# A change to a kernel

A Trainium2 kernel in raw Bass. Each change is traced through the code before it is run; then its result is given, and at the end why.

## The inputs

The reference program's inputs, by name, type and shape:

~~~text
x: float32 [32, 64, 128]
ctx_1024: float32 [32, 64, 128]
L0_attn_W_attn: float32 [256, 128]
L0_attn_alpha: float32 []
L0_attn_beta: float32 []
L0_attn_gamma: float32 []
L0_xattn_Wq: float32 [128, 128]
L0_xattn_bq: float32 [128]
L0_xattn_Wk: float32 [128, 128]
L0_xattn_bk: float32 [128]
L0_xattn_Wv: float32 [128, 128]
L0_xattn_bv: float32 [128]
L0_xattn_Wo: float32 [128, 128]
L0_xattn_bo: float32 [128]
L0_ffn_w1: float32 [512, 128]
L0_ffn_conv_w: float32 [512, 1, 3]
L0_ffn_conv_b: float32 [512]
L0_ffn_w2: float32 [128, 512]
L1_attn_wq: float32 [128, 128]
L1_attn_wk: float32 [128, 128]
L1_attn_wv: float32 [128, 128]
L1_attn_wo: float32 [128, 128]
L1_xattn_w_q: float32 [128, 128]
L1_xattn_b_q: float32 [128]
L1_xattn_w_k: float32 [128, 128]
L1_xattn_b_k: float32 [128]
L1_xattn_w_v: float32 [128, 128]
L1_xattn_b_v: float32 [128]
L1_xattn_w_o: float32 [128, 128]
L1_xattn_b_o: float32 [128]
L1_ffn_Wq: float32 [128, 128]
L1_ffn_bq: float32 [128]
L1_ffn_Wk: float32 [128, 128]
L1_ffn_bk: float32 [128]
L1_ffn_Wv: float32 [128, 128]
L1_ffn_bv: float32 [128]
L1_ffn_Wo: float32 [128, 128]
L1_ffn_bo: float32 [128]
L1_ffn_Wg: float32 [128, 8]
L1_ffn_bg: float32 [8]
L1_ffn_W1: float32 [8, 128, 512]
L1_ffn_b1: float32 [8, 512]
L1_ffn_W2: float32 [8, 512, 128]
L1_ffn_b2: float32 [8, 128]
~~~

## The kernel

This version passes the check below. Parts that the changes do not touch are left out, as marked.

~~~python
from contextlib import ExitStack
import concourse.bass as bass
import numpy as np
from concourse import mybir
F32 = mybir.dt.float32
F16 = mybir.dt.float16
BF16 = mybir.dt.bfloat16
ALU = mybir.AluOpType
ACT = mybir.ActivationFunctionType
AX_X = mybir.AxisListType.X
P = 128
B, S, D = 32, 64, 128
HEADS, HD = 16, 8
HIDDEN = 512
EXPERTS, ED = 8, 512
CT = 512
# ... lines 17 to 20 left out
G = 4
VW = 2 * (HD + 1)
NB = P // S
STREAMS = range(2)
TS = TILES // 2
# ... lines 26 to 49 stand in the diff
    return SPLITS.index(name) + 1
class Core:
    pass
def build(nc, ins, out):
# ... lines 54 to 61 left out
def allocate(nc, ctx):
    k = Core()
    def sb(name, shape, dt=F32):
        return ctx.enter_context(nc.sbuf_tensor(name, shape, dt))
    def bank(name, width):
        return ctx.enter_context(nc.psum_tensor(name, [P, width], F32))
    def sem(name):
        return ctx.enter_context(nc.semaphore(name))
# ... lines 70 to 75 stand in the diff
    k.w1c = sb("w1c", [P, 3, 2, HIDDEN], F16)
# ... lines 77 to 83 stand in the diff
    k.causalb = sb("causalb", [P, S], BF16)
    k.blockb = sb("blockb", [P, P], BF16)
    k.b2 = sb("b2", [EXPERTS, P])
    k.sel = sb("sel", [S, EXPERTS, P], F16)
# ... lines 88 to 90 left out
    k.scal = sb("scal", [P, 8])
    k.qs = sb("qs", [P, G, CT], F16)
# ... lines 93 to 97 left out
    k.x0 = sb("x0", [P, TILES, D])
    k.xh = sb("xh", [P, 2, CT], F16)
    k.ch = sb("ch", [P, 2, CT], F16)
    k.qh = sb("qh", [P, 2, CT], F16)
    k.kh = sb("kh", [P, 2, CT], F16)
    k.kh1 = sb("kh1", [P, 2, CT], F16)
    k.oh = sb("oh", [P, 2, CT], F16)
    k.xqh = sb("xqh", [P, 3, 2, CT], F16)
# ... lines 106 to 108 left out
    k.pt = sb("pt", [P, 2, 2, 2, PAIRS * P // 2], F16)
# ... lines 110 to 116 left out
    k.x1 = sb("x1", [P, TILES, D])
    k.x2 = sb("x2", [P, TILES, D])
    k.x6 = sb("x6", [P, TILES, D])
    k.xr = sb("xr", [P, TILES, D])
    k.st = sb("st", [P, TILES, 6])
# ... lines 122 to 127 left out
    k.gl = sb("gl", [P, TILES, EXPERTS])
    k.ge = sb("ge", [P, TILES, EXPERTS])
    k.gm = sb("gm", [P, 4, TILES])
    k.g = sb("g", [P, TILES, EXPERTS])
# ... lines 132 to 138 stand in the diff
    k.pS, k.pT, k.pG, k.pZ, k.pY = bank("pS", 1024), bank("pT", 1024), bank("pG", 1024), bank("pZ", 512), bank("pY", 512)
    k.w_in = sem("w_in")
    k.w_made = sem("w_made")
    k.w_pool = sem("w_pool")
    k.w_act = sem("w_act")
# ... lines 144 to 146 left out
    k.base_a = sem("base_a")
# ... lines 148 to 151 left out
    k.h_hi = sem("h_hi")
    k.h_lo_v = sem("h_lo_v")
    k.h_lo_p = sem("h_lo_p")
# ... lines 155 to 160 left out
    k.m_ln_aggr = sem("m_ln_aggr")
    k.m_ln_pool = sem("m_ln_pool")
    k.m_ln_rstd = sem("m_ln_rstd")
# ... lines 164 to 173 stand in the diff
    k.stack_k2 = sems("stack_k2")
    k.bank_filled = sems("bank_filled")
    k.hi_done = sems("hi_done")
    k.lo_done = sems("lo_done")
    k.values_hi = sems("values_hi")
    k.values_lo = sems("values_lo")
    k.scores = sems("scores")
# ... lines 181 to 192 left out
    k.base_done = sems("base_done")
# ... lines 194 to 233 left out
def shared_buffers(nc, k):
# ... lines 235 to 237 left out
    k.x3 = k.x5 = k.x1
    k.x4 = k.x2
    k.ot = k.z
    k.xa, k.base, k.xq = k.xb, k.om, k.om
    k.th, k.hid, k.hq = ([t[:, s, i, :] for s in STREAMS] for t, i in ((k.sx, 0), (k.sx, 1), (k.pr, 0)))
    k.hqb = [k.pt[:, s, 0, 0, :].bitcast(BF16) for s in STREAMS]
# ... lines 244 to 252 stand in the diff
    def const(name):
        o, n = CONSTS[name]
        return k.consts[:, o:o + n]
# ... lines 256 to 261 left out
    def w(name):
        i = WEIGHTS.index(name)
        return k.wp[:, 0, i * P:(i + 1) * P], k.wp[:, 1, i * P:(i + 1) * P]
    k.const, k.row, k.col, k.w = const, row, col, w
def prologue(nc, k, ins):
    with ExitStack() as ctx:
# ... lines 268 to 274 stand in the diff
        t1, t2 = k.sx[:, 1, 0, :], k.sx[:, 1, 1, :]
        u1, u2, u3 = k.pr[:, 0, 0, :], k.pr[:, 0, 1, :], k.r[:, 1, :]
        cb = k.z[0:1].rearrange("p t d -> p (t d)")
        ws = k.am[:].rearrange("p a b -> p (a b)")
        seltmp = k.pr[0:S, 1, :, :].rearrange("p a b -> p (a b)")
        with nc.Block() as block:
            @block.sync
            def _(sp):
                sp.dma_start(st_w1, ins["w1c"]).then_inc(k.w_in, 16)
                sp.dma_start(st_w2, ins["w2c"]).then_inc(k.w_in, 16)
                sp.dma_start(k.rows[:], ins["rows"].partition_broadcast(P)).then_inc(k.w_in, 16)
                for j in range(3):
                    sp.dma_start(conv[j], ins["conv"][j * HIDDEN:(j + 1) * HIDDEN].partition_broadcast(P)
                                 ).then_inc(k.w_in, 16)
                sp.dma_start(cb, ins["convb"]).then_inc(k.w_in, 16)
                sp.dma_start(k.consts[:], ins["consts"]).then_inc(k.w_in, 16)
                sp.dma_start(k.cols[:], ins["cols"]).then_inc(k.w_in, 16)
# ... lines 292 to 304 stand in the diff
            @block.gpsimd
            def _(pool):
                pool.memset(k.onesf[:], 1.0).then_inc(k.w_pool, 1)
# ... lines 308 to 311 left out
                pool.memset(k.xqh[:], 0.0).then_inc(k.w_pool, 1)
# ... lines 313 to 315 left out
                for n, v in enumerate(k.vb):
                    pool.memset(v[0:S, :, :, HD:HD + 1], 1.0).then_inc(k.w_pool, 1)
                    pool.memset(v[S:P, :, :, VW - 1:VW], 1.0).then_inc(k.w_pool, 1)
            @block.vector
            def _(dve):
                done = [0]
                def step(ins_):
# ... lines 323 to 329 stand in the diff
                step(nc.vector.tensor_copy(k.causalb[:], k.const("causal")))
# ... lines 331 to 336 stand in the diff
                step(nc.vector.tensor_tensor(k.convb[32:33, :], cb, k.convb[0:1, :], ALU.subtract))
                step(nc.vector.tensor_reduce(ws[:, 0:1], st_w1, AX_X, ALU.add, apply_absolute_value=True))
                step(nc.vector.tensor_reduce(ws[:, 1:2], st_w2, AX_X, ALU.add, apply_absolute_value=True))
# ... lines 340 to 344 left out
                for i, (src, t) in enumerate(((st_w1, t1), (st_w2, t2))):
# ... lines 346 to 350 left out
                    else:
                        step(nc.vector.tensor_scalar(k.w2q[:].rearrange("p b m -> p (b m)"), t, 1.0, None, ALU.min))
                for j, u in enumerate((u1, u2, u3)):
# ... lines 354 to 360 stand in the diff
                    step(nc.vector.memset(t[:].rearrange("p g j t -> p (g j t)").bitcast(F32), 0.0))
# ... lines 362 to 368 stand in the diff
    scale_sha = float(D) ** -0.5
    pY = k.pY[:]
    def toks(ap, s):
        return ap[..., s * ST:(s + 1) * ST]
    def own(s):
        return slice(s * TS, (s + 1) * TS)
    def tiles(ap):
        return ap.rearrange("p (t m) -> p t m", m=P)
    def flat(ap):
        return ap.rearrange("p a b -> p (a b)")
    def bank_s(s):
        return k.pS[:, 512 * s:512 * s + 512]
    def bank_t(s):
# ... lines 382 to 404 stand in the diff
        return bank, dst[:, 0, s * ST:(s + 1) * ST], dst[:, 1, s * ST:(s + 1) * ST], bias
    def up_bank(u):
        return (k.pZ[:], bank_s(0), bank_s(1))[u % 3]
# ... lines 408 to 412 left out
    with nc.Block() as block:
        @block.sync
        def _(sp):
            for s in STREAMS:
                sp.dma_start(k.xT[s], ins["xT"][:, bass.ds(chunk * CT + s * ST, ST)]).then_inc(k.in_xT[s], 16)
                sp.dma_start(k.cT[s], ins["cT"][:, bass.ds(chunk * CT + s * ST, ST)]).then_inc(k.in_cT[s], 16)
            for s in STREAMS:
                src = at(xs_d, chunk)[:, SEQS * s:SEQS * s + SEQS]
# ... lines 421 to 437 stand in the diff
                for twin in range(2):
                    sp.dma_start(dst[twin], toks(hl[:], s)).then_inc(spread[s], 16)
                sp.wait_ge(spread[s], 32)
# ... lines 441 to 457 stand in the diff
        @block.tensor
        def _(pe):
            ident = k.const("ident")
            def mm(o, a, b, start, stop):
                return nc.tensor.matmul(o, a, b, start=start, stop=stop)
            def mm3(o, a, b, start=True, stop=True):
                mm(o, a[0], b[0], start, False)
                mm(o, a[0], b[1], False, False)
                return mm(o, a[1], b[0], False, stop)
            def hl(t, s, i=None):
                lo = s * ST + (i or 0) * P
                n = ST if i is None else P
# ... lines 470 to 475 stand in the diff
                last.then_inc(k.bank_filled[s], 1)
            def transpose_tiles(src, bank, s):
                for i in range(TS):
                    last = nc.tensor.transpose(tiles(bank)[:, i, :], src[:, i, :], ident)
                last.then_inc(k.bank_filled[s], 1)
            def values(n, bank, s):
                for b in range(SEQS):
                    tok = slice(s * ST + b * S, s * ST + (b + 1) * S)
                    for h in range(2):
                        wv = [w.rearrange("p (a h d) -> p h a d", a=PAIRS, h=2)[:, h] for w in k.w(f"v{n}")]
                        last = mm3(bank[S * h:S * h + S, b * S:(b + 1) * S], (k.ch[:, 0, tok], k.ch[:, 1, tok]), wv)
                last.then_inc(k.bank_filled[s], 1)
            def scores(m, s, i):
# ... lines 489 to 493 left out
                for b in range(NB):
                    lo = s * ST + t * P + b * S
                    for g in range(2):
                        last = nc.tensor.matmul(bank_s(s)[S * b:S * b + S, 256 * g:256 * g + 256],
# ... lines 498 to 500 left out
            def transpose_probs(m, s, i):
# ... lines 502 to 505 left out
                for p in range(PAIRS // 2):
                    last = nc.tensor.transpose(bank_t(s)[:, p * P:(p + 1) * P], k.pr[:, s, n % 2, p * P:(p + 1) * P],
                                               ident)
                last.then_inc(k.probs_T[s], 1)
            def attend(m, s, i):
# ... lines 511 to 514 left out
                for b in range(NB):
                    for p in range(PAIRS // 2):
# ... lines 517 to 521 left out
                        last = nc.tensor.matmul(o[:, 0:VW], k.pt[:, s, n % 2, 1, tok], v[:, 0:VW],
                                                start=False, stop=True, skip_group_check=True)
                last.then_inc(k.attended[s], 1)
            def multi_head(m, stack_k):
# ... lines 526 to 532 stand in the diff
                            scores(m, s, i)
                    for s in STREAMS:
                        if 1 <= i <= STEPS:
# ... lines 536 to 539 left out
            def single_head_scores(n, s):
                pe.wait_ge(k.lo_done[s], split(f"sk{n}"))
                bank = bank_s(s)[:, 0:ST]
                mm(bank, k.identb[:], k.blockb[:, None, :].to_broadcast([P, TS, P]), True, True)
                for i in range(TS):
                    q, key = hl(k.qh, s, i), hl(k.kh, s, i)
                    for a, b in ((0, 0), (0, 1), (1, 0)):
                        last = nc.tensor.matmul(tiles(bank)[:, i, :], q[a], key[b], start=False, stop=(a == 1),
                                                skip_group_check=True)
                last.then_inc(k.bank_filled[s], 1)
# ... lines 550 to 552 left out
            def single_head_attend(n, s):
                pe.wait_ge(k.lo_done[s], split(f"sp{n}"))
                for i in range(TS):
                    last = mm3(tiles(bank_g(s)[:, 0:ST])[:, i, :], hl(k.vh, s, i), hl(k.pth, s, i))
                last.then_inc(k.bank_filled[s], 1)
            def single_head_out(n, s, wo):
                pe.wait_ge(k.lo_done[s], split(f"so{n}"))
# ... lines 560 to 582 stand in the diff
            for s in STREAMS:
                pe.wait_ge(k.ln_done[s], TS)
# ... lines 585 to 593 stand in the diff
                transpose_tiles(k.om[:, own(s)], bank_g(s)[:, 0:ST], s)
            for s in STREAMS:
                pe.wait_ge(k.lo_done[s], split("o1"))
                project_tiles(k.w("o1"), k.oh, bank_t(s)[:, 0:ST], s)
# ... lines 598 to 600 left out
            def conv(s, i):
# ... lines 602 to 604 left out
                for tap in range(3):
                    wt = [k.w1c[:, tap, c, :] for c in (0, 1)]
                    last = mm3(bank_s(s), hl(k.xqh[:, tap], s, i), wt, start=False, stop=(tap == 2))
                last.then_inc(k.conv_done[s], 1)
            def down_ternary(s, i):
# ... lines 610 to 613 left out
                for b in range(HB):
                    last = nc.tensor.transpose(hb[:, b * P:(b + 1) * P], k.hqb[s][:, b * P:(b + 1) * P], k.identb[:])
# ... lines 616 to 619 left out
                for b in range(HB):
                    last = mm(bank_g(s)[:, i * P:(i + 1) * P], k.hqT[s][:, b, :], k.w2q[:, b, :], b == 0, b == HB - 1)
# ... lines 622 to 640 left out
                project_tiles(k.w("rv"), k.xh, bank_g(s)[:, 0:ST], s)
# ... lines 642 to 647 left out
            for s in STREAMS:
                single_head_out(0, s, "ro")
            for s in STREAMS:
                pe.wait_ge(k.ln_done[s], 4 * TS)
# ... lines 652 to 660 stand in the diff
                transpose_tiles(k.om[:, own(s)], bank_g(s)[:, 0:ST], s)
            for s in STREAMS:
                pe.wait_ge(k.lo_done[s], split("o2"))
                project_tiles(k.w("o2"), k.oh, bank_t(s)[:, 0:ST], s)
# ... lines 665 to 667 left out
            for s in STREAMS:
                pe.wait_ge(k.lo_done[s], split("x5"))
                project("fq", k.xh, bank_s(s)[:, 0:ST], s)
                project("fk", k.xh, bank_t(s)[:, 0:ST], s)
                project_tiles(k.w("fv"), k.xh, bank_g(s)[:, 0:ST], s)
# ... lines 673 to 683 left out
            for s in STREAMS:
                pe.wait_ge(k.lo_done[s], split("x6"))
                for i in range(TS):
                    last = mm3(bank_t(s)[:, i * EXPERTS:(i + 1) * EXPERTS], hl(k.x6h, s, i),
                               (k.wg[:, 0, :], k.wg[:, 1, :]))
                last.then_inc(k.bank_filled[s], 1)
            def up(e, j):
# ... lines 691 to 699 left out
                cols = slice((EB * e + j) * P, (EB * e + j + 1) * P)
                mm3(up_bank(u), (k.w1e[:, 0, cols], k.w1e[:, 1, cols]), (k.x6h[:, 0, :], k.x6h[:, 1, :])
                    ).then_inc(k.up_done, 1)
            def gates_T(s):
                pe.wait_ge(k.gate_v[s], 6)
                for i in range(TS):
                    last = nc.tensor.transpose(bank_g(s)[0:EXPERTS, i * P:(i + 1) * P], k.g[:, s * TS + i, :], ident)
                last.then_inc(k.bank_filled[s], 1)
            def down(e):
# ... lines 709 to 714 left out
                for j in range(EB):
                    cols = slice((EB * e + j) * P, (EB * e + j + 1) * P)
                    h = k.hh[:, e % 2, j, :, :]
                    last = mm3(pY, (k.w2e[:, 0, cols], k.w2e[:, 1, cols]), (h[:, 0, :], h[:, 1, :]),
# ... lines 719 to 734 left out
            for t in range(TILES):
                last = nc.tensor.transpose(tiles(pY)[:, t, :], k.acc[:, t * P:(t + 1) * P], ident)
            last.then_inc(k.y_T, 1)
        @block.scalar
        def _(act):
            def hi(name, s):
                bank, dst, _, bias = split_of(name, s)
                act.wait_ge(k.bank_filled[s], filled(name))
                if bias is None:
                    i = nc.scalar.copy(dst, bank)
                else:
                    i = nc.scalar.activation(dst, bank, ACT.Identity, bias=k.col(bias))
                i.then_inc(k.hi_done[s], 1)
# ... lines 748 to 753 stand in the diff
                    c = h * (HD + 1)
                    nc.scalar.copy(o[S * h:S * h + S, :, c:c + HD], src).then_inc(k.values_hi[s], 1)
            def probs_hi(m, s, i):
# ... lines 757 to 760 left out
                nc.scalar.copy(k.pt[:, s, n % 2, 0, :], bank_t(s)).then_inc(k.probs_hi[s], 1)
# ... lines 762 to 786 left out
            def single_head(n):
                for s in STREAMS:
                    act.wait_ge(k.s_shift[s], n + 1)
                    nc.scalar.activation(flat(k.sp[s]), flat(k.ssx[s]), ACT.Exp, scale=scale_sha).then_inc(k.s_exp[s], 1)
                hi_both(f"sp{n}")
                hi_both(f"so{n}")
            for s in STREAMS:
                act.wait_ge(k.in_xT[s], 16)
                nc.scalar.copy(k.xh[:, 0, s * ST:(s + 1) * ST], k.xT[s]).then_inc(k.hi_done[s], 1)
# ... lines 796 to 819 stand in the diff
            def hidden_int(s, i):
                act.wait_ge(k.h_magic[s], i + 1)
                if i:
                    act.wait_ge(k.h_T[s], i)
                nc.scalar.activation(k.hqb[s], k.hq[s], ACT.Identity, bias=k.scal[:, 2:3]).then_inc(k.h_int[s], 1)
            def tanh(s, i):
                act.wait_ge(k.conv_done[s], i + 1)
                nc.scalar.activation(k.th[s], bank_s(s), ACT.Tanh).then_inc(k.tanh_done[s], 1)
            def hidden_T(s, i):
# ... lines 829 to 831 left out
                nc.scalar.copy(flat(k.hqT[s]), bank_t(s)[:, 0:256].bitcast(BF16)).then_inc(k.h_copied[s], 1)
# ... lines 833 to 843 left out
            for s in STREAMS:
                act.wait_ge(k.rope_done[s], 1)
                nc.scalar.copy(k.qh[:, 0, s * ST:(s + 1) * ST], k.rc[s]).then_inc(k.hi_done[s], 1)
            for s in STREAMS:
                act.wait_ge(k.rope_done[s], 2)
                act.wait_ge(k.stack_k2[s], 64)
                nc.scalar.copy(k.kh[:, 0, s * ST:(s + 1) * ST], k.rc[s]).then_inc(k.hi_done[s], 1)
# ... lines 851 to 857 stand in the diff
            for s in STREAMS:
                hi("sq1", s)
                hi("sk1", s)
                act.wait_ge(k.v_biased[s], 1)
                nc.scalar.copy(k.vh[:, 0, s * ST:(s + 1) * ST], k.ra[s]).then_inc(k.hi_done[s], 1)
            single_head(1)
            hi_both("x6")
            for s in STREAMS:
                act.wait_ge(k.gate_v[s], 3)
                nc.scalar.activation(flat(k.ge[:, own(s)]), flat(k.gl[:, own(s)]), ACT.Exp).then_inc(k.gate_e[s], 1)
            def relu(e, j):
                u, n = (EB + 1) * e + j, EB * e + j
                act.wait_ge(k.up_done, u + 1)
                if j == EB:
                    if e > 1:
# ... lines 873 to 882 stand in the diff
                    if (e, j) == (0, EB):
                        for s in STREAMS:
                            src = bank_g(s)[0:EXPERTS, 0:ST]
                            act.wait_ge(k.bank_filled[s], filled("gt"))
                            nc.scalar.copy(k.gT[:, s * ST:(s + 1) * ST], src).then_inc(k.gT_f32[s], 1)
                            nc.scalar.copy(k.gTh[0:EXPERTS, s * ST:(s + 1) * ST], src).then_inc(k.gT_hi[s], 1)
                    relu(e, j)
        @block.vector
        def _(dve):
            V = nc.vector
            def lo(name, s):
                bank, h, l, bias = split_of(name, s)
                dve.wait_ge(k.hi_done[s], split(name))
# ... lines 896 to 899 left out
                i.then_inc(k.lo_done[s], 1)
            def lo_both(name):
                for s in STREAMS:
                    lo(name, s)
            def lo_of(t, src, name, s):
# ... lines 905 to 910 stand in the diff
                for h, src in enumerate(values_of(m, s)):
                    c, rows = h * (HD + 1), slice(S * h, S * h + S)
                    V.tensor_tensor(o[rows, :, VW + c:VW + c + HD], src, o[rows, :, c:c + HD],
                                    ALU.subtract).then_inc(k.values_lo[s], 1)
            def row_max(m, s, i):
                n = STEPS * m + i
                dve.wait_ge(k.scores[s], n + 1)
# ... lines 918 to 943 left out
            def out_norm(m, s, t):
# ... lines 945 to 948 left out
                dst = k.osum[:, s, :] if m == 0 else k.om[:, s * TS + t, :]
# ... lines 950 to 996 left out
            def single_head(n, dst, base):
# ... lines 998 to 1009 left out
                for s in STREAMS:
                    dve.wait_ge(k.s_max[s], 2 * n + 2)
                    V.reciprocal(k.sm[:, 2, own(s)], k.sm[:, 1, own(s)]).then_inc(k.s_recip[s], 1)
                lo_both(f"sp{n}")
                lo_both(f"so{n}")
                for s in STREAMS:
                    dve.wait_ge(k.bank_filled[s], filled(f"sy{n}"))
# ... lines 1017 to 1019 left out
                    for i in range(TS):
                        t = s * TS + i
                        V.scalar_tensor_tensor(dst[:, t, :], tiles(bank_t(s)[:, 0:ST])[:, i, :], k.sm[:, 2, t:t + 1],
                                               base[:, t, :], ALU.mult, ALU.add).then_inc(k.z_done[s], 1)
            for s in STREAMS:
# ... lines 1025 to 1049 stand in the diff
            layernorm(1, k.x2, lambda s: (k.z_done[s], 1))
            for s in STREAMS:
                dve.wait_ge(k.ln_done[s], 2 * TS)
# ... lines 1053 to 1058 left out
            for s in STREAMS:
                dve.wait_ge(k.q_scale[s], 1)
                V.reciprocal(k.am[:, 2, own(s)], k.am[:, 1, own(s)]).then_inc(k.q_scale[s], 1)
# ... lines 1062 to 1124 left out
            for n, name in enumerate(("rqs", "rks")):
                cos = k.const("cos")[:, None, :].to_broadcast([P, SEQS, S])
                sin = k.const("sin")[:, None, :].to_broadcast([P, SEQS, S])
                for s in STREAMS:
                    bank = (bank_s, bank_t)[n](s)
# ... lines 1130 to 1132 left out
                    V.tensor_tensor(by_seq(k.ra[s]), by_seq(bank[:, 0:ST]), cos, ALU.mult).then_inc(k.rope_a[s], 1)
                    V.tensor_tensor(by_seq(k.rb[s]), by_seq(bank[:, ST:2 * ST]), sin, ALU.mult).then_inc(k.rope_a[s], 1)
                for s in STREAMS:
                    dve.wait_ge(k.rope_a[s], 2 * n + 2)
                    if n:
                        dve.wait_ge(k.lo_done[s], split("sq0"))
                    V.tensor_tensor(k.rc[s], k.ra[s], k.rb[s], ALU.add).then_inc(k.rope_done[s], 1)
                for s in STREAMS:
                    dve.wait_ge(k.rope_done[s], n + 1)
                    lo_of((k.qh, k.kh)[n], k.rc[s], ("sq0", "sk0")[n], s)
            lo_both("sv0")
# ... lines 1144 to 1150 stand in the diff
            layernorm(4, k.x5, lambda s: (k.z_done[s], 2 + 2 * TS))
            lo_both("x5")
            for s in STREAMS:
                lo("sq1", s)
                lo("sk1", s)
                dve.wait_ge(k.bank_filled[s], filled("sv1"))
                V.tensor_tensor(tiles(k.ra[s]), tiles(bank_g(s)[:, 0:ST]),
                                k.row("fv")[:, None, :].to_broadcast([P, TS, D]), ALU.add).then_inc(k.v_biased[s], 1)
# ... lines 1159 to 1183 left out
            def weigh(e):
                dve.wait_ge(k.down_e, e + 1)
                dve.wait_ge(k.up_read, (EB + 1) * (e + 1))
                if e:
                    dve.wait_ge(k.acc_done, e)
                V.tensor_tensor(k.ym[:], pY, k.gB[:, e % 2, :], ALU.mult).then_inc(k.y_scaled, 1)
            for n in range(EXPERTS * EB):
                e, j = n // EB, n % EB
# ... lines 1192 to 1201 stand in the diff
                        src = bank_g(s)[0:EXPERTS, 0:ST]
                        dve.wait_ge(k.gT_hi[s], 1)
                        V.tensor_tensor(k.gTh[32:32 + EXPERTS, s * ST:(s + 1) * ST], src,
                                        k.gTh[0:EXPERTS, s * ST:(s + 1) * ST], ALU.subtract).then_inc(k.gT_lo[s], 1)
# ... lines 1206 to 1213 left out
            V.tensor_tensor(flat(k.ot[:]), pY, flat(k.xr[:]), ALU.add).then_inc(k.m_sum, 1)
# ... lines 1215 to 1225 left out
        def _(pool):
            Q = nc.gpsimd
# ... lines 1228 to 1249 left out
            for s in STREAMS:
                pool.wait_ge(k.z_done[s], 2 + 3 * TS)
                Q.tensor_tensor(k.xr[:, own(s)], k.x5[:, own(s)], k.x6[:, own(s)], ALU.add).then_inc(k.xr_done[s], 1)
            def add_up(e):
# ... lines 1254 to 1256 left out
                else:
                    pool.wait_ge(k.acc_init, 1)
                Q.tensor_tensor(k.acc[:], k.acc[:], k.ym[:], ALU.add).then_inc(k.acc_done, 1)
# ... lines 1260 to 1266 stand in the diff
            add_up(EXPERTS - 1)
            pool.wait_ge(k.m_ln_aggr, TILES)
            Q.tensor_scalar(k.ve[:], k.mv[:, :, 1], EPS, None, ALU.add).then_inc(k.m_ln_pool, 1)
            pool.wait_ge(k.m_ln_pool, 1)
            Q.tensor_tensor(k.rstd[:], k.ve[:], k.half[:], ALU.pow).then_inc(k.m_ln_rstd, 1)
def _constants():
# ... lines 1273 to 1280 left out
    inv = (1.0 / np.float32(10000.0) ** (np.arange(0, D, 2, dtype=np.float32) / np.float32(D))).astype(np.float32)
    ang = np.outer(np.arange(S, dtype=np.float32), inv).astype(np.float32)
    c[:, 448:512] = np.repeat(np.cos(ang).T, 2, axis=0)
# ... lines 1284 to 1289 stand in the diff
    return c, sel.reshape(S, EXPERTS * P)
def kernel(**inputs):
    from concourse import bacc
    from concourse.bass_utils import run_bass_kernel_spmd
    a = {n: np.asarray(v) for n, v in inputs.items()}
# ... lines 1295 to 1308 stand in the diff
        "x": a["x"].reshape(B * S, D),
# ... lines 1310 to 1315 stand in the diff
        "w1c": t(a["L0_ffn_w1"]),
# ... lines 1317 to 1322 stand in the diff
                                a["L0_attn_gamma"].reshape(1)]),
        "conv": t(a["L0_ffn_conv_w"].reshape(HIDDEN, 3)).reshape(-1),
        "b2": a["L1_ffn_b2"],
# ... lines 1326 to 1329 left out
    in_map, ins = {}, {}
    for name, v in arrays.items():
        v = np.ascontiguousarray(v)
        in_map[f"in_{name}"] = v
        ins[name] = nc.dram_tensor(f"in_{name}", v.shape, F32, kind="ExternalInput").ap()
# ... lines 1335 to 1338 left out
~~~

## The check

Each version is built for the chip and then run in the instruction-level simulator with its race detector on. The run must end, and the outputs must be finite and agree with the reference within bounds. A version can fail by a data race, a semaphore race, a deadlock, NaN or inf, wrong values, a read of memory that it has not written, or a refusal by the build. The simulator fills memory that was never written with NaN and refuses most reads of bytes that still belong to an earlier tile.

## Change 1, to the kernel above

~~~diff
--- before.py
+++ after.py
@@ -26,24 +26,27 @@
 ST = CT // 2
 SEQS = CB // 2
 STEPS = 2 * TS
+RB = 2
 EB = ED // P
 HB = HIDDEN // P
 MAGIC = 12582912.0
 NEG = -1.0e30
 EPS = 1e-5
-WEIGHTS = ["q0", "k0", "q1", "k1", "v1", "o1", "rq", "rk", "rqs", "rks", "rv", "ro",
-           "q2", "k2", "v2", "o2", "fq", "fk", "fv", "fo"]
-COLS = ["q1", "k1", "v1", "q2", "k2", "v2", "fq", "fk"]
+WEIGHTS = ["k0", "k1", "v1", "o1", "rq", "rk", "rqs", "rks", "rv", "ro",
+           "k2", "v2", "o2", "fq", "fk", "fv", "fo"]
+ATTENTIONS = 3
+COLS = ["k1", "v1", "k2", "v2", "fq", "fk"]
+QCOL, B1COL = len(COLS), len(COLS) + 2 * G
 ROWS = {"o1": (0, 128), "o2": (128, 128), "fo": (256, 128), "fv": (384, 128), "bg": (512, 8), "abg": (520, 3)}
 NROW = 523
 CONSTS = {"ident": (0, 128), "mean": (128, 128), "causal": (256, 64), "block": (320, 128),
-          "cos": (448, 64), "sin": (512, 64)}
-NCONST = 576
-FILLS = ["q0", "k0", "k1", "v1", "v2", "mc", "k2", "x1", "q1", "o1", "y1", "xq", "x3",
+          "cos": (448, 64), "sin": (512, 64), "is_lo": (576, 1)}
+NCONST = 577
+FILLS = ["k0", "k1", "mc", "v1", "v2", "q0", "k2", "x1", "q1", "o1", "y1", "xq", "x3",
          "rq", "rqs", "rk", "rks", "sv0", "ss0", "sp0", "so0", "sy0", "x4",
          "q2", "o2", "y2", "x5", "sq1", "sk1", "sv1", "ss1", "sp1", "so1", "sy1", "x6", "gl", "gt"]
-SPLITS = ["x", "c", "q0", "k0", "k1", "k2", "x1", "q1", "o1", "xq", "x3", "sq0", "sk0", "sv0", "sp0",
-          "so0", "x4", "q2", "o2", "x5", "sq1", "sk1", "sv1", "sp1", "so1", "x6"]
+SPLITS = ["x", "c", "k0", "k1", "k2", "x1", "o1", "xq", "x3", "sq0", "sk0", "sv0", "sp0",
+          "so0", "x4", "o2", "x5", "sq1", "sk1", "sv1", "sp1", "so1", "x6"]
 def filled(name):
     return FILLS.index(name) + 1
 def split(name):
@@ -70,6 +73,7 @@
     def sems(name):
         return [sem(f"{name}{s}") for s in STREAMS]
     k.wp = sb("wp", [P, 2, len(WEIGHTS) * P], F16)
+    k.wq = sb("wq", [P, 2, ATTENTIONS * G * P], F16)
     k.wg = sb("wg", [P, 2, EXPERTS], F16)
     k.w1e = sb("w1e", [P, 2, EXPERTS * ED], F16)
     k.w2e = sb("w2e", [P, 2, EXPERTS * EB * P], F16)
@@ -77,7 +81,8 @@
     k.w2q = sb("w2q", [P, HB, P], BF16)
     k.convb = sb("convb", [S, HIDDEN], F16)
     k.c2 = sb("c2", [P, 1])
-    k.cols = sb("cols", [P, len(COLS) + EXPERTS * EB])
+    k.cols = sb("cols", [P, B1COL + EXPERTS * EB])
+    k.qcol_lo = sb("qcol_lo", [P, 2 * G])
     k.rows = sb("rows", [P, NROW])
     k.consts = sb("consts", [P, NCONST])
     k.identb = sb("identb", [P, P], BF16)
@@ -132,7 +137,7 @@
     k.gT = sb("gT", [EXPERTS, CT])
     k.gTh = sb("gTh", [S, CT], F16)
     k.gB = sb("gB", [P, 2, CT])
-    k.r = sb("r", [P, 4, CT])
+    k.r = sb("r", [P, RB, CT])
     k.hh = sb("hh", [P, 2, EB, 2, CT], F16)
     k.ym = sb("ym", [P, CT])
     k.acc = sb("acc", [P, CT])
@@ -164,10 +169,10 @@
     k.in_xdup = sems("in_xdup")
     k.in_xT = sems("in_xT")
     k.in_cT = sems("in_cT")
-    k.spread_q = sems("spread_q")
     k.spread_k0 = sems("spread_k0")
     k.spread_k1 = sems("spread_k1")
     k.spread_k2 = sems("spread_k2")
+    k.q_masked = sems("q_masked")
     k.stack_q = sems("stack_q")
     k.stack_k0 = sems("stack_k0")
     k.stack_k1 = sems("stack_k1")
@@ -244,9 +249,9 @@
     k.hqT = [k.pt[:, s, 0, 1, :].bitcast(BF16).rearrange("p (b m) -> p b m", b=HB) for s in STREAMS]
     k.ra, k.rb, k.rc = ([t[:, s, 1, a:a + ST] for s in STREAMS] for t, a in ((k.pr, 0), (k.pr, ST), (k.sx, 0)))
     k.xT, k.cT = k.ra, k.rb
+    k.q_lo = [k.pt[:, s, 0].rearrange("p l (g t) -> p (l g) t", t=ST) for s in STREAMS]
     k.xdup = [k.sx[:, s, 0, :].rearrange("p (b d) -> p b d", d=D) for s in STREAMS]
     k.ssx, k.sp = ([t[:, s, 0, 0:ST].rearrange("p (t m) -> p t m", m=P) for s in STREAMS] for t in (k.sx, k.pr))
-    k.q_scratch = [nc.dram_tensor(f"q_scratch{s}", (4 * P, ST), F16, kind="Internal").ap() for s in STREAMS]
     k.k_scratch = [[nc.dram_tensor(f"k_scratch{n}{s}", (4 * P, ST), F16, kind="Internal").ap() for s in STREAMS]
                    for n in range(3)]
 def named_parts(k):
@@ -268,7 +273,8 @@
         st_w1e = k.ks0[:].rearrange("p g j t -> p (g j t)").bitcast(F32)
         st_w2e = k.ks1[:].rearrange("p g j t -> p (g j t)").bitcast(F32)
         st = k.hh[:].rearrange("p q b l t -> p (q b l t)").bitcast(F32)
-        st_wp, st_wg = st[:, 0:len(WEIGHTS) * P], st[:, 3072:3072 + EXPERTS]
+        nwp, nwq = len(WEIGHTS) * P, ATTENTIONS * G * P
+        st_wp, st_wq, st_wg = st[:, 0:nwp], st[:, nwp:nwp + nwq], st[:, nwp + nwq:nwp + nwq + EXPERTS]
         conv = [k.gB[:, 0, :], k.gB[:, 1, :], k.r[:, 0, :]]
         st_w1 = k.sx[:, 0, 0, :]
         st_w2 = k.sx[:, 0, 1, :]
@@ -292,13 +298,15 @@
                 sp.dma_start(k.b2[:], ins["b2"]).then_inc(k.w_in, 16)
                 sp.dma_start(seltmp, ins["sel"]).then_inc(k.w_in, 16)
                 sp.dma_start(st_wg, ins["wg"]).then_inc(k.w_in, 16)
+                sp.dma_start(st_wq, ins["wq"]).then_inc(k.w_in, 16)
                 sp.dma_start(st_wp, ins["wp"]).then_inc(k.w_in, 16)
                 sp.dma_start(st_w1e, ins["w1e"]).then_inc(k.w_in, 16)
                 sp.dma_start(st_w2e, ins["w2e"]).then_inc(k.w_in, 16)
             @block.scalar
             def _(act):
-                act.wait_ge(k.w_in, 16 * 15)
+                act.wait_ge(k.w_in, 16 * 16)
                 nc.scalar.copy(k.wp[:, 0, :], st_wp).then_inc(k.w_act, 1)
+                nc.scalar.copy(k.wq[:, 0, :], st_wq).then_inc(k.w_act, 1)
                 nc.scalar.copy(k.wg[:, 0, :], st_wg).then_inc(k.w_act, 1)
                 nc.scalar.copy(k.w1e[:, 0, :], st_w1e).then_inc(k.w_act, 1)
                 nc.scalar.copy(k.w2e[:, 0, :], st_w2e).then_inc(k.w_act, 1)
@@ -323,7 +331,7 @@
                     ins_.then_inc(k.w_made, 1)
                     done[0] += 1
                     dve.wait_ge(k.w_made, done[0])
-                dve.wait_ge(k.w_in, 16 * 15)
+                dve.wait_ge(k.w_in, 16 * 16)
                 step(nc.vector.tensor_scalar(k.scal[:, 0:1], k.row("abg")[:, 0:1], 1.0, None, ALU.add))
                 step(nc.vector.tensor_scalar(k.scal[:, 1:2], k.row("abg")[:, 2:3], -1.0, None, ALU.mult))
                 step(nc.vector.tensor_copy(k.identb[:], k.const("ident")))
@@ -331,6 +339,8 @@
                 step(nc.vector.tensor_copy(k.blockb[:], k.const("block")))
                 step(nc.vector.memset(k.scal[:, 2:3], -MAGIC))
                 step(nc.vector.tensor_copy(k.sel[:].rearrange("p e m -> p (e m)"), seltmp))
+                for g in range(2 * G):
+                    step(nc.vector.tensor_tensor(k.qcol_lo[:, g:g + 1], k.cols[:, QCOL + g:QCOL + g + 1], k.const("is_lo"), ALU.mult))
                 dve.wait_ge(k.w_pool, 15)
                 step(nc.vector.tensor_scalar(cb, cb, 0.5, None, ALU.mult))
                 step(nc.vector.tensor_copy(k.convb[0:1, :], cb))
@@ -354,7 +364,7 @@
                     step(nc.vector.tensor_tensor(u, t1, conv[j], ALU.mult))
                     step(nc.vector.tensor_copy(k.w1c[:, j, 0, :], u))
                     step(nc.vector.tensor_tensor(k.w1c[:, j, 1, :], u, k.w1c[:, j, 0, :], ALU.subtract))
-                for n, (full, hl) in enumerate(((st_wp, k.wp), (st_wg, k.wg), (st_w1e, k.w1e), (st_w2e, k.w2e))):
+                for n, (full, hl) in enumerate(((st_wp, k.wp), (st_wq, k.wq), (st_wg, k.wg), (st_w1e, k.w1e), (st_w2e, k.w2e))):
                     dve.wait_ge(k.w_act, n + 1)
                     step(nc.vector.tensor_tensor(hl[:, 1, :], full, hl[:, 0, :], ALU.subtract))
                 for t in k.ks[0:2]:
@@ -362,7 +372,7 @@
             @block.tensor
             def _(pe):
                 pe.wait_ge(k.w_pool, 2)
-                pe.wait_ge(k.w_made, 12)
+                pe.wait_ge(k.w_made, 12 + 2 * G)
                 nc.tensor.matmul(k.pG[:, 0:2], k.onesf[:], ws[:, 0:2], start=True, stop=True).then_inc(k.w_pe, 1)
 def chunk_block(nc, k, ins, out, chunk):
     scale_mha = float(HD) ** -0.5
@@ -382,23 +392,25 @@
         return k.pT[:, 512 * s:512 * s + 512]
     def bank_g(s):
         return k.pG[:, 512 * s:512 * s + 512]
+    def stacked_bank(s, g):
+        return (bank_s(s), bank_t(s))[g // 2][:, g % 2 * ST:g % 2 * ST + ST]
     def attended_view(s):
         return bank_g(s)[:, 0:PAIRS * 2 * VW].rearrange("p (a l h d) -> p a l h d", a=PAIRS, l=2, h=2)
     def values_of(m, s):
         if m == 0:
             return [k.xdup[s][S * h:S * h + S].rearrange("p b (a h d) -> p (b a) h d", a=PAIRS, h=2)[:, :, h]
                     for h in range(2)]
-        bank = (bank_s(s), bank_t(s))[m - 1]
-        return [bank[S * h:S * h + S, 0:ST].rearrange("p (c d) -> p c d", d=HD) for h in range(2)]
+        bank = bank_g(s)[:, (m - 1) * ST:m * ST]
+        return [bank[S * h:S * h + S].rearrange("p (c d) -> p c d", d=HD) for h in range(2)]
     def values_buffer(m, s):
         return k.vb[m][:, SEQS * s:SEQS * s + SEQS].rearrange("p b a w -> p (b a) w")
     def split_of(name, s):
         S_, T_, G_ = bank_s(s)[:, 0:ST], bank_t(s)[:, 0:ST], bank_g(s)[:, 0:ST]
         bank, dst, bias = {
-            "q0": (S_, k.qh, None), "k0": (T_, k.kh, None), "k1": (G_, k.kh1, "k1"), "k2": (T_, k.kh, "k2"),
-            "x1": (G_, k.xh, None), "q1": (S_, k.qh, "q1"), "o1": (G_, k.oh, "v1"), "xq": (G_, k.xqh[:, 1], None),
+            "k0": (S_, k.kh, None), "k1": (bank_s(s)[:, ST:2 * ST], k.kh1, "k1"), "k2": (T_, k.kh, "k2"),
+            "x1": (G_, k.xh, None), "o1": (G_, k.oh, "v1"), "xq": (G_, k.xqh[:, 1], None),
             "x3": (G_, k.xh, None), "sv0": (G_, k.vh, None), "sp0": (T_, k.pth, None), "so0": (G_, k.oh, None),
-            "x4": (G_, k.xh, None), "q2": (S_, k.qh, "q2"), "o2": (G_, k.oh, "v2"), "x5": (G_, k.xh, None),
+            "x4": (G_, k.xh, None), "o2": (G_, k.oh, "v2"), "x5": (G_, k.xh, None),
             "sq1": (S_, k.qh, "fq"), "sk1": (T_, k.kh, "fk"), "sp1": (T_, k.pth, None), "so1": (G_, k.oh, None),
             "x6": (G_, k.x6h, None),
         }[name]
@@ -421,17 +433,6 @@
                 sp.dma_start(k.xdup[s][0:S], src).then_inc(k.in_xdup[s], 16)
                 sp.dma_start(k.xdup[s][S:P], src).then_inc(k.in_xdup[s], 16)
             sp.dma_start(k.x0[:], at(x0_d, chunk)).then_inc(k.in_x, 16)
-            def stack_queries(n, s):
-                sp.wait_ge(k.lo_done[s], split(f"q{n}"))
-                dst = k.q_scratch[s].rearrange("(d a b) t -> a d b t", a=2, b=2)
-                for part in range(2):
-                    src = toks(k.qh[:, part], s)[:, None, :].to_broadcast([P, 2, ST])
-                    sp.dma_start(dst[part], src).then_inc(k.spread_q[s], 16)
-                if n:
-                    sp.wait_ge(k.scores[s], STEPS * n)
-                sp.wait_ge(k.spread_q[s], 32 * (n + 1))
-                sp.dma_start(toks(k.qs[:], s), k.q_scratch[s].rearrange("(g p) t -> p g t", g=G)
-                             ).then_inc(k.stack_q[s], 16)
             def stack_keys(n, s, hl, spread, stacked):
                 sp.wait_ge(k.lo_done[s], split(f"k{n}"))
                 dst = k.k_scratch[n][s].rearrange("(d a b) t -> a d b t", a=2, b=2)
@@ -441,17 +442,10 @@
                 src = k.k_scratch[n][s].rearrange("(g j p) t -> j p g t", g=G, j=4)
                 for j in range(4):
                     sp.dma_start(toks(k.ks[n][32 * j:32 * j + 32, :, j, :], s), src[j]).then_inc(stacked[s], 16)
-            for s in STREAMS:
-                stack_queries(0, s)
-                stack_keys(0, s, k.kh, k.spread_k0, k.stack_k0)
-            for s in STREAMS:
-                stack_keys(1, s, k.kh1, k.spread_k1, k.stack_k1)
-            for s in STREAMS:
-                stack_queries(1, s)
-            for s in STREAMS:
-                stack_keys(2, s, k.kh, k.spread_k2, k.stack_k2)
-            for s in STREAMS:
-                stack_queries(2, s)
+            for n, hl, spread, stacked in ((0, k.kh, k.spread_k0, k.stack_k0), (1, k.kh1, k.spread_k1, k.stack_k1),
+                                           (2, k.kh, k.spread_k2, k.stack_k2)):
+                for s in STREAMS:
+                    stack_keys(n, s, hl, spread, stacked)
             sp.wait_ge(k.m_ln_done, TILES)
             sp.dma_start(at(out_d, chunk), k.ot[:]).then_inc(k.out_done, 16)
             sp.wait_ge(k.out_done, 16)
@@ -470,6 +464,11 @@
                 return t[:, 0, lo:lo + n], t[:, 1, lo:lo + n]
             def project(w, src, bank, s):
                 mm3(bank, k.w(w), hl(src, s)).then_inc(k.bank_filled[s], 1)
+            def project_queries(m, s):
+                for g in range(G):
+                    cols = slice((G * m + g) * P, (G * m + g + 1) * P)
+                    last = mm3(stacked_bank(s, g), (k.wq[:, 0, cols], k.wq[:, 1, cols]), hl(k.xh, s))
+                last.then_inc(k.bank_filled[s], 1)
             def project_tiles(w, src, bank, s):
                 for i in range(TS):
                     last = mm3(tiles(bank)[:, i, :], hl(src, s, i), w)
@@ -526,7 +525,7 @@
                 for i in range(STEPS + 2):
                     for s in STREAMS:
                         if i == 0:
-                            pe.wait_ge(k.stack_q[s], 16 * (m + 1))
+                            pe.wait_ge(k.stack_q[s], G * (m + 1))
                             pe.wait_ge(stack_k[s], 64)
                             pe.wait_ge(k.values_lo[s], 2 * (m + 1))
                         if i < STEPS:
@@ -560,23 +559,20 @@
                 project_tiles(k.w(wo), k.oh, bank_t(s)[:, 0:ST], s)
             for s in STREAMS:
                 pe.wait_ge(k.lo_done[s], split("x"))
-                project("q0", k.xh, bank_s(s)[:, 0:ST], s)
-                project("k0", k.xh, bank_t(s)[:, 0:ST], s)
+                project("k0", k.xh, bank_s(s)[:, 0:ST], s)
                 pe.wait_ge(k.lo_done[s], split("c"))
-                project("k1", k.ch, bank_g(s)[:, 0:ST], s)
-            for s in STREAMS:
-                pe.wait_ge(k.lo_done[s], split("q0"))
-                values(1, bank_s(s), s)
-                pe.wait_ge(k.lo_done[s], split("k0"))
-                values(2, bank_t(s), s)
-                pe.wait_ge(k.lo_done[s], split("k1"))
+                project("k1", k.ch, bank_s(s)[:, ST:2 * ST], s)
+            for s in STREAMS:
                 pe.wait_ge(k.in_x, 16)
                 for i in range(TS):
-                    last = mm(tiles(bank_g(s)[:, 0:ST])[:, i, :], k.const("mean"), k.x0[:, s * TS + i, :], True, True)
+                    last = mm(tiles(bank_t(s)[:, 0:ST])[:, i, :], k.const("mean"), k.x0[:, s * TS + i, :], True, True)
                 last.then_inc(k.bank_filled[s], 1)
-            for s in STREAMS:
-                pe.wait_ge(k.values_lo[s], 6)
+                for m in (1, 2):
+                    values(m, bank_g(s)[:, (m - 1) * ST:m * ST], s)
+            for s in STREAMS:
+                pe.wait_ge(k.lo_done[s], split("k1"))
                 pe.wait_ge(k.base_done[s], 1)
+                project_queries(0, s)
             multi_head(0, k.stack_k0)
             for s in STREAMS:
                 project("k2", k.ch, bank_t(s)[:, 0:ST], s)
@@ -585,9 +581,7 @@
                 transpose_tiles(k.x1[:, own(s)], bank_g(s)[:, 0:ST], s)
             for s in STREAMS:
                 pe.wait_ge(k.lo_done[s], split("x1"))
-                project("q1", k.xh, bank_s(s)[:, 0:ST], s)
-            for s in STREAMS:
-                pe.wait_ge(k.lo_done[s], split("q1"))
+                project_queries(1, s)
             multi_head(1, k.stack_k1)
             for s in STREAMS:
                 pe.wait_ge(k.attn_out[s], TS * 2)
@@ -652,9 +646,7 @@
                 transpose_tiles(k.x4[:, own(s)], bank_g(s)[:, 0:ST], s)
             for s in STREAMS:
                 pe.wait_ge(k.lo_done[s], split("x4"))
-                project("q2", k.xh, bank_s(s)[:, 0:ST], s)
-            for s in STREAMS:
-                pe.wait_ge(k.lo_done[s], split("q2"))
+                project_queries(2, s)
             multi_head(2, k.stack_k2)
             for s in STREAMS:
                 pe.wait_ge(k.attn_out[s], TS * 3)
@@ -748,6 +740,13 @@
             def hi_both(name):
                 for s in STREAMS:
                     hi(name, s)
+            def mask_queries(m, s):
+                act.wait_ge(k.bank_filled[s], filled(f"q{m}"))
+                for g in range(G):
+                    c = G * (m - 1) + g
+                    bias = 0.0 if m == 0 else k.qcol_lo[:, c:c + 1]
+                    nc.scalar.activation(k.q_lo[s][:, g, :], stacked_bank(s, g), ACT.Identity, scale=k.const("is_lo"),
+                                         bias=bias).then_inc(k.q_masked[s], 1)
             def values_hi(m, s):
                 o = values_buffer(m, s)
                 for h, src in enumerate(values_of(m, s)):
@@ -796,24 +795,25 @@
                 act.wait_ge(k.in_cT[s], 16)
                 nc.scalar.copy(k.ch[:, 0, s * ST:(s + 1) * ST], k.cT[s]).then_inc(k.hi_done[s], 1)
             for s in STREAMS:
-                for n in ("q0", "k0", "k1"):
+                act.wait_ge(k.bank_filled[s], filled("k1"))
+                for n in ("k0", "k1"):
                     hi(n, s)
             for s in STREAMS:
                 act.wait_ge(k.in_xdup[s], 32)
                 values_hi(0, s)
             for s in STREAMS:
-                act.wait_ge(k.bank_filled[s], filled("v1"))
+                act.wait_ge(k.bank_filled[s], filled("v2"))
                 values_hi(1, s)
-                act.wait_ge(k.bank_filled[s], filled("v2"))
                 values_hi(2, s)
+            for s in STREAMS:
+                mask_queries(0, s)
             multi_head(0)
             for s in STREAMS:
                 act.wait_ge(k.stack_k0[s], 64)
                 hi("k2", s)
             hi_both("x1")
             for s in STREAMS:
-                act.wait_ge(k.stack_q[s], 16)
-                hi("q1", s)
+                mask_queries(1, s)
             multi_head(1)
             hi_both("o1")
             hi_both("xq")
@@ -851,7 +851,8 @@
                 hi("sv0", s)
             single_head(0)
             hi_both("x4")
-            hi_both("q2")
+            for s in STREAMS:
+                mask_queries(2, s)
             multi_head(2)
             hi_both("o2")
             hi_both("x5")
@@ -873,10 +874,10 @@
                         act.wait_ge(k.y_scaled, e - 1)
                     nc.scalar.copy(k.gB[:, e % 2, :], up_bank(u)).then_inc(k.up_read, 1)
                     return
-                if n > 3:
-                    act.wait_ge((k.h_lo_v, k.h_lo_p)[n % 2], (n - 4) // 2 + 1)
-                c = len(COLS) + n
-                nc.scalar.activation(k.r[:, n % 4, :], up_bank(u), ACT.Relu, bias=k.cols[:, c:c + 1]
+                if n >= RB:
+                    act.wait_ge((k.h_lo_v, k.h_lo_p)[n % 2], (n - RB) // 2 + 1)
+                c = B1COL + n
+                nc.scalar.activation(k.r[:, n % RB, :], up_bank(u), ACT.Relu, bias=k.cols[:, c:c + 1]
                                      ).then_inc(k.up_read, 1)
             for e in range(EXPERTS):
                 for j in range(EB + 1):
@@ -905,6 +906,16 @@
                 dve.wait_ge(k.hi_done[s], split(name))
                 V.tensor_tensor(t[:, 1, s * ST:(s + 1) * ST], src, t[:, 0, s * ST:(s + 1) * ST], ALU.subtract
                                 ).then_inc(k.lo_done[s], 1)
+            def stack_queries(m, s):
+                for g in range(G):
+                    dve.wait_ge(k.q_masked[s], G * m + g + 1)
+                    dst, bank, hi = toks(k.qs[:, g], s), stacked_bank(s, g), k.q_lo[s][:, g, :]
+                    if m == 0:
+                        i = V.tensor_tensor(dst, bank, hi, ALU.subtract)
+                    else:
+                        c = QCOL + G * (m - 1) + g
+                        i = V.scalar_tensor_tensor(dst, bank, k.cols[:, c:c + 1], hi, ALU.add, ALU.subtract)
+                    i.then_inc(k.stack_q[s], 1)
             def values_lo(m, s):
                 o = values_buffer(m, s)
                 dve.wait_ge(k.values_hi[s], 2 * (m + 1))
@@ -1025,25 +1036,28 @@
                 lo_of(k.xh, k.xT[s], "x", s)
                 lo_of(k.ch, k.cT[s], "c", s)
             for s in STREAMS:
-                for n in ("q0", "k0", "k1"):
+                for n in ("k0", "k1"):
                     lo(n, s)
             for s in STREAMS:
                 values_lo(0, s)
+            for s in STREAMS:
+                dve.wait_ge(k.bank_filled[s], filled("mc"))
+                dve.wait_ge(k.base_a, 1)
+                V.scalar_tensor_tensor(flat(k.base[:, own(s)]), bank_t(s)[:, 0:ST], k.scal[:, 1:2],
+                                       flat(k.xa[:, own(s)]), ALU.mult, ALU.add).then_inc(k.base_done[s], 1)
             for s in STREAMS:
                 values_lo(1, s)
                 values_lo(2, s)
             for s in STREAMS:
-                dve.wait_ge(k.bank_filled[s], filled("mc"))
-                dve.wait_ge(k.base_a, 1)
-                V.scalar_tensor_tensor(flat(k.base[:, own(s)]), bank_g(s)[:, 0:ST], k.scal[:, 1:2],
-                                       flat(k.xa[:, own(s)]), ALU.mult, ALU.add).then_inc(k.base_done[s], 1)
+                stack_queries(0, s)
             for s in STREAMS:
                 dve.wait_ge(k.base_done[s], 1)
             multi_head(0)
             lo_both("k2")
             layernorm(0, k.x1, lambda s: (k.attn_out[s], TS))
             lo_both("x1")
-            lo_both("q1")
+            for s in STREAMS:
+                stack_queries(1, s)
             multi_head(1)
             lo_both("o1")
             residual(1, "y1")
@@ -1144,7 +1158,8 @@
             single_head(0, k.z, k.x3)
             layernorm(3, k.x4, lambda s: (k.z_done[s], 1 + 2 * TS))
             lo_both("x4")
-            lo_both("q2")
+            for s in STREAMS:
+                stack_queries(2, s)
             multi_head(2)
             lo_both("o2")
             residual(2, "y2")
@@ -1192,10 +1207,10 @@
                 dve.wait_ge(k.up_read, (EB + 1) * e + j + 1)
                 if e > 1:
                     dve.wait_ge(k.down_e, e - 1)
-                V.tensor_copy(k.hh[:, e % 2, j, 0, :], k.r[:, n % 4, :]).then_inc(k.h_hi, 1)
+                V.tensor_copy(k.hh[:, e % 2, j, 0, :], k.r[:, n % RB, :]).then_inc(k.h_hi, 1)
                 if n % 2 == 0:
                     dve.wait_ge(k.h_hi, n + 1)
-                    V.tensor_tensor(k.hh[:, e % 2, j, 1, :], k.r[:, n % 4, :], k.hh[:, e % 2, j, 0, :], ALU.subtract
+                    V.tensor_tensor(k.hh[:, e % 2, j, 1, :], k.r[:, n % RB, :], k.hh[:, e % 2, j, 0, :], ALU.subtract
                                     ).then_inc(k.h_lo_v, 1)
                 if n == EB - 1:
                     for s in STREAMS:
@@ -1260,7 +1275,7 @@
             for n in range(1, EXPERTS * EB, 2):
                 e, j = n // EB, n % EB
                 pool.wait_ge(k.h_hi, n + 1)
-                Q.tensor_tensor(k.hh[:, e % 2, j, 1, :], k.r[:, n % 4, :], k.hh[:, e % 2, j, 0, :], ALU.subtract
+                Q.tensor_tensor(k.hh[:, e % 2, j, 1, :], k.r[:, n % RB, :], k.hh[:, e % 2, j, 0, :], ALU.subtract
                                 ).then_inc(k.h_lo_p, 1)
                 if e and j == 3:
                     add_up(e - 1)
@@ -1284,6 +1299,7 @@
     sin = np.repeat(np.sin(ang).T, 2, axis=0)
     sin[0::2] *= -1
     c[:, 512:576] = sin
+    c[:, 576] = q % 4 >= 2
     sel = np.zeros((S, EXPERTS, P), np.float32)
     for e in range(EXPERTS):
         sel[e, e] = sel[32 + e, e] = 1.0
@@ -1295,14 +1311,16 @@
     t = np.transpose
     swap = np.arange(D) ^ 1
     rq, rk = t(a["L1_attn_wq"]), t(a["L1_attn_wk"])
+    feature = (np.arange(G * P) // (4 * HD) * HD + np.arange(G * P) // 4 % HD)
+    queries = {0: t(a["L0_attn_W_attn"][:D]), 1: t(a["L0_xattn_Wq"]), 2: a["L1_xattn_w_q"]}
     blocks = {
-        "q0": t(a["L0_attn_W_attn"][:D]), "k0": t(a["L0_attn_W_attn"][D:]),
-        "q1": t(a["L0_xattn_Wq"]), "k1": t(a["L0_xattn_Wk"]), "v1": t(a["L0_xattn_Wv"]), "o1": t(a["L0_xattn_Wo"]),
+        "k0": t(a["L0_attn_W_attn"][D:]),
+        "k1": t(a["L0_xattn_Wk"]), "v1": t(a["L0_xattn_Wv"]), "o1": t(a["L0_xattn_Wo"]),
         "rq": rq, "rk": rk, "rqs": rq[:, swap], "rks": rk[:, swap], "rv": t(a["L1_attn_wv"]), "ro": t(a["L1_attn_wo"]),
-        "q2": a["L1_xattn_w_q"], "k2": a["L1_xattn_w_k"], "v2": a["L1_xattn_w_v"], "o2": a["L1_xattn_w_o"],
+        "k2": a["L1_xattn_w_k"], "v2": a["L1_xattn_w_v"], "o2": a["L1_xattn_w_o"],
         "fq": a["L1_ffn_Wq"], "fk": a["L1_ffn_Wk"], "fv": a["L1_ffn_Wv"], "fo": a["L1_ffn_Wo"],
     }
-    columns = {"q1": "L0_xattn_bq", "k1": "L0_xattn_bk", "v1": "L0_xattn_bv", "q2": "L1_xattn_b_q",
+    columns = {"k1": "L0_xattn_bk", "v1": "L0_xattn_bv",
                "k2": "L1_xattn_b_k", "v2": "L1_xattn_b_v", "fq": "L1_ffn_bq", "fk": "L1_ffn_bk"}
     consts, sel = _constants()
     arrays = {
@@ -1310,6 +1328,7 @@
         "xT": t(a["x"].reshape(B * S, D)),
         "cT": t(a["ctx_1024"].reshape(B * S, D)),
         "wp": np.concatenate([blocks[n] for n in WEIGHTS], axis=1),
+        "wq": np.concatenate([queries[m][:, feature] for m in range(ATTENTIONS)], axis=1),
         "wg": a["L1_ffn_Wg"],
         "w1e": t(a["L1_ffn_W1"], (1, 0, 2)).reshape(D, EXPERTS * ED),
         "w2e": t(a["L1_ffn_W2"].reshape(EXPERTS, EB, P, D), (2, 0, 1, 3)).reshape(P, EXPERTS * EB * D),
@@ -1317,6 +1336,7 @@
         "w2c": t(a["L0_ffn_w2"].reshape(D, HB, P), (2, 1, 0)).reshape(P, HB * D),
         "convb": a["L0_ffn_conv_b"].reshape(1, HIDDEN),
         "cols": np.concatenate([a[columns[n]].reshape(D, 1) for n in COLS]
+                               + [t(a[n][feature].reshape(G, P)) for n in ("L0_xattn_bq", "L1_xattn_b_q")]
                                + [t(a["L1_ffn_b1"].reshape(EXPERTS * EB, P))], axis=1),
         "rows": np.concatenate([a["L0_xattn_bo"], a["L1_xattn_b_o"], a["L1_ffn_bo"], a["L1_ffn_bv"], a["L1_ffn_bg"],
                                 a["L0_attn_alpha"].reshape(1), a["L0_attn_beta"].reshape(1),
~~~

### Trace

**Step 1. Hunks in order.**
- Constants: `RB = 2`; `WEIGHTS` goes from 20 to 17, `COLS` from 8 to 6; new `QCOL`, `B1COL`, `is_lo`, and new orders in `FILLS` and `SPLITS`.
- Buffers: `wq`, `qcol_lo` and wider `cols` are added; `r` goes from 4 slots to `RB`.
- Semaphores: `spread_q` out, `q_masked` in.
- Views: `q_lo` on `pt[:, s, 0]`; `q_scratch` gone.
- Prologue: staging offsets, a sixteenth DMA, one more ACT copy, eight `qcol_lo` steps, PE threshold `12 + 2 * G`.
- Banks: `stacked_bank`; the values move to `bank_g`; k0 and k1 share `bank_s`; the mean goes to `bank_t`.
- Sync: `stack_queries` leaves the DMA queue.
- PE: `project_queries`, and waits removed before `multi_head`.
- ACT: `mask_queries`. DVE: `stack_queries`; `base` moves up.
- Experts: `r` is indexed modulo `RB`.
- Host: `feature`, `wq`, bias columns.

**Step 2. Is the new row order the old one?** The old scratch view `(d a b) t` put feature d, part a, copy b at row 4d+2a+b. `feature` is r//32\*8 + (r//4)%8 = r//4. The low part is a=1, which is r%4≥2, as in `c[:, 576] = q % 4 >= 2`. In high rows the mask gives 0 and `qs` receives fp16(bank). In low rows the mask gives fp16(q), and the subtraction leaves the remainder. With a bias, ACT computes is_lo\*x + is_lo\*b, and DVE computes (x+b) − that. Columns 6 to 9 hold q1 and 10 to 13 hold q2, matching `QCOL + G * (m - 1) + g`. The expert biases start at 14 = `B1COL`. The arithmetic agrees.

**Step 3. Prologue.** `hh` as fp32 is 2·4·2·512/2 = 4096 columns. The staging ends at 2176+1536+8 = 3720. Sixteen DMAs make 256, the value both engines wait for. ACT copies wp, wq, wg, w1e, w2e, and the DVE loop takes the same order with `n + 1`. DVE steps before the two reductions were 7+3, so the second reduction was step 12; eight inserted steps make it 20 = `12 + 2 * G`. `conv[2]` and `u3` use `r` slots 0 and 1, both still present.

**Step 4. Space.** wq adds 6144 bytes per partition, wp loses 1536, `r` loses 4096, and the small arrays add about 60. Growth is near 570 bytes. The total cannot be formed from the printed lines.

**Step 5. Fill and split counts.** PE per stream: k0=1, k1=2, mean=3, v1=4, v2=5, q0=6, then k2=7, x1=8, q1=9. This is the order of `FILLS`. DVE splits: x=1, c=2, k0=3, k1=4, k2=5, x1=6, also in order. Later q2 stands between x4 and o2 in both lists as required, without a split.

**Step 6. Can the PE overwrite a bank still being read?** `project_queries(0, s)` writes `bank_s` and `bank_t`. `lo_done ≥ split("k1")` closes k0 and k1, and `base_done ≥ 1` closes the mean. For m=1, `split("x1")` follows k2's split, so `bank_t` is free. For m=2, x4 follows the reads of the single-head output.

The removed `pe.wait_ge(k.values_lo[s], 6)` protected the value banks. `attend` now writes `bank_g` after `stack_q ≥ 4`. DVE issues `values_lo(1)`, `values_lo(2)` and only then `stack_queries(0, s)`. The Trainium skill calls the VectorE queue strict FIFO, with a next operation not starting until the pipe empties, so the reads precede that increment. The data in `vb[1]` and `vb[2]` still has `values_lo ≥ 2 * (m + 1)`.

PE writes to k1's half while ACT reads k0's half are prevented by `act.wait_ge(k.bank_filled[s], filled("k1"))`; v1 and v2 likewise by `filled("v2")`.

**Step 7. Do ACT and DVE read one bank together?** After `hi("k0")`, DVE may run `lo("k0")` while ACT runs `hi("k1")` in the same `bank_s`. `values_lo(1)` waits for 4 increments while ACT may be in `values_hi(2)` on `bank_g`. `stack_queries` at g=0 needs `q_masked ≥ 1` while ACT reads g=1 in the same bank. No printed wait orders these pairs. The Trainium skill's PSUM page says that two engines reading one bank and quadrant raise a collision on silicon, reads included. The accesses are reads of disjoint columns, so no value depends on their order; a race over contents needs a write. Whether the simulator's detector counts a pair of reads is not shown. This remains an open risk.

**Step 8. `q_lo` and `qs`.** `pt[:, s, 0]` is [P, 2, 512], viewed as [P, 4, 256] with uniform stride. For m=1, `mask_queries` waits `filled("q1") = 9`, after all PE reads of `pt` in the first attention. For m=2, the PE reads of `hqb` and `hqT` precede q2 on the PE. `probs_hi` refills slot 0 only after scores, which wait `stack_q ≥ G * (m + 1)`, hence after the last DVE read of `q_lo`. `qs` is rewritten after q(m) is filled, and the earlier scores precede that on the PE queue.

**Step 9. Removed `lo_done` q1/q2 waits.** They protected `bank_s` before scores. The `stack_q` wait in `multi_head`, 8 at m=1 and 12 at m=2, follows both ACT's and DVE's reads, as each DVE step waits on `q_masked`.

**Step 10. `r` with two slots.** n=2 waits `h_lo_v ≥ 1`; n=3 waits `h_lo_p ≥ 1`; n=31 waits `h_lo_p ≥ 15`, which is n=29. The slot's earlier user has the same parity, and each low half follows its `h_hi`. Pool's `add_up(e - 1)` comes at n=4e+3; relu 4e+7 then waits on Pool's n=4e+5. For e=1, relu 11 needs `add_up(0)`, whose inputs come from expert 0. The PE's interleaving is left out, but no printed wait closes a cycle.

**Step 11. Operands and start-up order.** ACT's scale is [P,1] fp32 in SBUF, and so is its bias for m=1 and m=2. DVE has one PSUM tensor and one SBUF tensor. PE reaches q0 after k1's split and `base`; neither needs q0. `base` needs the mean fill and Pool's `base_a`. The moved block makes no cycle.

**Step 12. Weighing.** Layout, counts and buffer reuse close. The riskiest new access is the PE write of `attend` into `bank_g`, closed by `stack_q` behind the value reads. The leading doubt is the concurrent ACT and DVE reads of step 7, a bank conflict if pairs of reads are counted; space comes second. A pass is forecast by a modest margin.

Verdict before the run: it passes the check (chance of passing: 60 in 100).

### Result

The version failed with a data race.

~~~text
PsumBankConflict: PSUM bank conflict (core 0): DVE READ(pS) and the earlier Activation READ(pS) both use PSUM bank 0, partitions 0-31, and nothing orders them: the earlier instruction is Activation instruction #11 and engine DVE is only synchronized with Activation instructions through #10.
Prior Instruction I-1845 : ACT Activation wait:S[bank_filled0]>=2 out=[dt.float16@kh1_set:[[1024, 128], [1, 256]]] in=[dt.float32@pS_set+256:[[1024, 128], [1, 256]], dt.float32@cols_set:[[46, 128], [1, 1]], 1, 0] func=ActivationFunctionType.Identity  update:S[hi_done0]++1
Current Instruction I-2320 : DVE TensorTensor wait:S[hi_done0]>=3 out=[dt.float16@kh_set+512:[[1024, 128], [1, 256]]] in=[dt.float32@pS_set:[[1024, 128], [1, 256]], dt.float16@kh_set:[[1024, 128], [1, 256]]] op=AluOpType.subtract  update:S[lo_done0]++1
~~~

## Trying a fix

Step 7 found this fault: `lo("k0")`, I-2320, waits only `hi_done0` >= 3 while ACT #11, `hi("k1")`, I-1845, still reads PSUM bank 0 of `pS`. Each DVE reader must wait for ACT's last read of its bank, in `values_lo` and `stack_queries` too.

~~~diff
--- before.py
+++ after.py
@@ -909,5 +909,5 @@
             def stack_queries(m, s):
                 for g in range(G):
-                    dve.wait_ge(k.q_masked[s], G * m + g + 1)
+                    dve.wait_ge(k.q_masked[s], G * m + g // 2 * 2 + 2)
                     dst, bank, hi = toks(k.qs[:, g], s), stacked_bank(s, g), k.q_lo[s][:, g, :]
                     if m == 0:
@@ -1037,4 +1037,5 @@
                 lo_of(k.ch, k.cT[s], "c", s)
             for s in STREAMS:
+                dve.wait_ge(k.hi_done[s], split("k1"))
                 for n in ("k0", "k1"):
                     lo(n, s)
@@ -1047,4 +1048,5 @@
                                        flat(k.xa[:, own(s)]), ALU.mult, ALU.add).then_inc(k.base_done[s], 1)
             for s in STREAMS:
+                dve.wait_ge(k.values_hi[s], 6)
                 values_lo(1, s)
                 values_lo(2, s)
~~~

`hi_done` reaches 4 and `values_hi` reaches 6 only after ACT's last reads of the shared banks. The masks release `bank_s` at 2 and `bank_t` at 4, counted from `G * m`. ACT needs no DVE work behind these waits, so they close no cycle, and they add no space. The remaining risk is a second fault that this early stop hid, such as a bank reuse in the left-out lines; a pass is likely. Chance of passing: 85 in 100.

The patched version passed the check.

The pass confirms that ordering `lo("k0")` behind `hi("k1")` removes the reported conflict; the patched version was not run on a chip. The patch cures the fault and keeps both projections in one bank. It gives up only the overlap of ACT and DVE reads within a bank. The waits for `values_hi` and `q_masked` mend two sibling pairs, and no run tested any of the three hunks alone.

## Why change 1 failed

The deciding rule is in the Trainium skill's PSUM page: two engines in one bank and quadrant at once collide, reads included, even at disjoint columns. Before the change q0, k0 and k1 stood in `S_`, `T_` and `G_`, and v1 and v2 in separate banks, so a wait for ACT's copy of the same result was enough. The added `filled("k1")` wait orders PE's writes before ACT's reads, and leaves ACT and DVE unordered. Results on a chip can be harmed: overlapping reads measured on trn2 raised `PSUM_COLLISION` and mostly returned wrong data. This kernel on a chip: not run.

The trace in hindsight. Step 7 went wrong in its weighing, not its search. It named the exact pair, found no ordering wait and cited the collision rule, then set it aside with "a race over contents needs a write". A bank conflict is about simultaneous access, not contents, and the result counts this conflict of two reads as a data race.

Its two other pairs, in `values_lo(1)` and `stack_queries`, are likewise unordered in the failing version; the run stopped before showing them, and the patched version orders both. Step 12 then left the verdict on a pass despite a missing order that step 7 had found.

Step 6 also overstated VectorE: only a held instruction waits for all earlier ones to finish, and the DRAIN is no visibility fence. Queue order was the usable part. Step 5's "in both lists" is a slip that did no harm: q2 stands between x4 and o2 in `FILLS` only, since the new `SPLITS` has no q2.

To carry over. When a change packs two results into one PSUM bank, check every pair of accesses by two different engines on that bank and quadrant for an ordering wait, ACT reads against DVE reads at disjoint columns included. A producer's fill wait does not supply it.
